# A change to a kernel

A Trainium2 kernel in raw Bass. Each change is traced through the code before it is run; then its result is given, and at the end why.

## The inputs

From the reference program:

~~~python
kernel_name = 'mk_conv_attn_hybrid_d2_conv_nhwc128_r4_65f8a1'
~~~

The reference program's inputs, by name, type and shape:

~~~text
x: float32 [8, 16, 16, 32]
L0_conv_w_in: float32 [32, 32]
L0_conv_b_in: float32 [32]
L0_conv_dw_w: float32 [3, 3, 1, 32]
L0_conv_dw_b: float32 [32]
L0_conv_ln_g: float32 [32]
L0_conv_ln_b: float32 [32]
L0_conv_w_off: float32 [32, 144]
L0_conv_b_off: float32 [144]
L0_conv_w_msk: float32 [32, 72]
L0_conv_b_msk: float32 [72]
L0_conv_w_out: float32 [32, 32]
L0_conv_b_out: float32 [32]
L1_ffn_router_w: float32 [32, 8]
L1_ffn_router_b: float32 [8]
L1_ffn_expert_w: float32 [8, 32, 32]
L1_ffn_expert_b: float32 [8, 32]
~~~

## The kernel

This version passes the check below. Parts that the changes do not touch are left out, as marked.

~~~python
from contextlib import ExitStack
import concourse.bass as bass
from concourse import mybir
F32 = mybir.dt.float32
I32 = mybir.dt.int32
ALU = mybir.AluOpType
ACT = mybir.ActivationFunctionType
AX = mybir.AxisListType.X
NI, H, W, C = 8, 16, 16, 32
P = NI * H
G, GC = 8, 4
K = 3
NP = K * K
NOFF, NMSK = 2 * NP * G, NP * G
NPROJ = NOFF + NMSK
PAD = 2 * NI
D = K
TW = 2 * K - 1
NX = 4
CHUNKS = tuple((x0, NX) for x0 in range(0, W, NX))
NCH = len(CHUNKS)
NJ = W * G
SLOTS = 3
PADY = K - 1
HP = H + 2 * PADY
VECTOR_PAIRS = ((0, 0), (1, 0), (0, 1), (0, 2), (1, 1), (1, 2))
POOL_PAIRS = ((2, 0), (2, 1), (2, 2))
PAIRS_OF_ROW = (((0, 0),), ((1, 0), (0, 1)), ((0, 2), (2, 0), (1, 1)), ((2, 1), (1, 2)), ((2, 2),))
PIECES = (((0, 2), (2, 5)), ((0, 5),), ((0, 5),), ((0, 5),), ((0, 2), (2, 4), (4, 5)))
HALVES = 2
GA = 2
GI = NI // GA
GT = GI * HALVES
NT = NI * HALVES
NE = 8
GN_EPS, CONV_EPS, LN_EPS = 1e-5, 1e-6, 1e-5
SCORE_BOUND = float(C)
LOG_EXP = "natural_log_exp_and_others"
OUT_OF_RACE = -1e30
WARM = {"start": 5, "group sums": 5, "squares": 4, "normalised": 1, "hats": 22, "layer norm": 5,
        "projection weights": 1,
        "second token norm": 2}
def bcast(ap, dim, n):
    shape = list(ap.shape)
    return ap.unsqueeze(dim).to_broadcast(shape[:dim] + [n] + shape[dim:])
def hybrid_block(nc, a, out):
    with ExitStack() as ctx:
        def sb(name, shape, dt=F32):
            return ctx.enter_context(nc.sbuf_tensor(name, shape, dt))
        def sem(name):
            return ctx.enter_context(nc.semaphore(name))
# ... lines 52 to 63 left out
        router_b_all = sb("router_b_all", [P, NE])
# ... lines 65 to 70 left out
        ones = sb("ones", [P, P])
        neg_bound = sb("neg_bound", [P, 1])
        minus_one = sb("minus_one", [P, 1])
        eps = sb("eps", [P, 2])
# ... lines 75 to 138 left out
        tok_v = sb("tok_v", [P, NT])
        tok_d = sb("tok_d", [P, NT])
        tok_r = sb("tok_r", [P, NT])
# ... lines 142 to 152 left out
        def late_part(i):
            return late[:, i * NT * C:(i + 1) * NT * C]
# ... lines 155 to 161 left out
        logit = sb("logit", [P, NT, NE])
        lsame = sb("lsame", [P, NT, NE])
        first = sb("first", [P, NT, NE])
        second = sb("second", [P, NT, NE])
        l_rest = sb("l_rest", [P, NT, NE])
        top = sb("top", [P, 7, NT])
# ... lines 168 to 174 left out
        ps = ctx.enter_context(nc.psum_tensor("ps", [P, 8, 512], F32))
        image_dram = nc.dram_tensor("image_dram", [P, W * C], F32).ap()
        x_in, vec_in, ln_in, w_in_in, b_in_in, proj_in, tok_in, late_in, img_stored, img_spread, img_in, stored = (
            sem(n) for n in ("x_in", "vec_in", "ln_in", "w_in_in", "b_in_in", "proj_in", "tok_in", "late_in",
                             "img_stored", "img_spread", "img_in", "stored"))
        pool_step, step, act_step = sem("pool_step"), sem("step"), sem("act_step")
        ones_ready, consts, conv_w_ready, w_in_ready, proj_w_ready, x_tok_ready, taps_paired, tok_less_ready, late_ready, my_made, den_ready, pool_lower_ready, pool_weighted, middle_ready, edges_ready, tok2_ready, values_ready, gate_ready, pair_summed = (
            sem(n) for n in ("ones_ready", "consts", "conv_w_ready", "w_in_ready", "proj_w_ready", "x_tok_ready", "taps_paired", "tok_less_ready", "late_ready",
                             "my_made", "den_ready", "pool_lower_ready", "pool_weighted", "middle_ready", "edges_ready", "tok2_ready", "values_ready", "gate_ready", "pair_summed"))
        (xT_done, vec_T, ln_T, x_mean, x_var, conv_done, x_proj_done, conv_T, proj_done, coef_done, image_T, flag_sum,
         taps_used, samp_T, tok_turned, tokT_done, varT_done, ln_back, scores_done, pv_done, att_done, ln2T_done, logits_done,
         gateT_done, experts_done, residual_done, bias_done) = (
            sem(n) for n in ("xT_done", "vec_T", "ln_T", "x_mean", "x_var", "conv_done", "x_proj_done", "conv_T",
                             "proj_done", "coef_done", "image_T", "flag_sum", "taps_used", "samp_T", "tok_turned",
                             "tokT_done", "varT_done", "ln_back", "scores_done", "pv_done", "att_done", "ln2T_done", "logits_done", "gateT_done",
# ... lines 190 to 206 left out
        def pbank(b, n=512, at=0):
            return ps[:, b, at:at + n]
        proj_ps = ps[:, :, :].rearrange("p b (t j) -> p (b t) j", t=2)
        CHUNK_SLOT = (12, 8, 4, 0)
        ACT_LOWER = (2, 3)
        COEF = (0, 2)
        MY = (4, 5)
        SAMPLED, SPARE = 6, 7
        PAIRED = 3
        SAMP_T = (7, 1, 2, 3)
        TOK_T, VAR_T = (5, 0), (4, 1)
        TOK_TURNED, PV = 3, 6
        SCORE = (4, 5, 6, 7, 0, 1, 2, 3)
        ATT_OUT = (5, 1)
        LN_BACK = (4, 5)
        EXPERT = (5, 3, 4, 1, 0, 3, 4, 2)
        EXPERT_ORDER = (0, 1, 2, 3, 4, 7, 5, 6)
        GATE_T = 5
        ACT_GATED = (3, 7)
        VECTOR_GATED = (0, 1, 2, 4, 5, 6)
        POOL_SUMS = ((0, 0, 2), (1, 0, 2))
        def pixels_of(ty):
            lo, hi = max(0, K - 1 - ty), min(H, H + K - 1 - ty)
            return lo, hi
        def columns_of(ch):
            x0, nx = CHUNKS[ch]
            return slice(x0 * G, (x0 + nx) * G)
        def offsets_of(ch):
            slot = CHUNK_SLOT[ch]
            return proj_ps[:, slot:slot + NX, 0:NOFF].rearrange("p x (s g) -> p x s g", g=G)
        def hats_of(ch, d):
            return hat[:, :, d, columns_of(ch)].rearrange("p s (x g) -> p x s g", g=G)
        def my_bank(i):
            return pbank(MY[i % 2], K * NJ).rearrange("p (k j) -> p k j", k=K)
        def y_weights(engine, ky, dy, dst):
            return engine.tensor_tensor(dst, prob[:, ky:NP:K, :], hat[:, NP + ky:2 * NP:K, dy, :], ALU.mult)
        def x_weights(engine, ky, dy, rows):
            return engine.tensor_tensor(prod[:, ky, dy].rearrange("p (k d) j -> p k d j", d=D), bcast(rows, 2, D),
                                        hat[:, ky:NP:K, :, :], ALU.mult)
        def coef_rows(ty, t0, t1):
            b = COEF[ty % len(COEF)]
            return ps[:, b:b + 2, :].rearrange("p b j -> p (b j)")[:, t0 * P:t1 * P]
        def pieces_ready(ty, piece):
            return sum(len(p) for p in PIECES[:ty]) + piece + 1
        sampled = pbank(SAMPLED, GC * NJ).rearrange("p (c j) -> p j c", c=GC)
        def tokens_of(t, ga, side):
            return t.rearrange("n y (b s h) c -> s (y b) n (h c)", s=2, h=HALVES)[side, :, ga * GI:(ga + 1) * GI, :]
        def on_chip(buf, ga, side):
            return buf[64 * side:64 * side + 64, ga, :, :, :].rearrange("p n h c -> p n (h c)")
        def gated_by_channel(ga, q0, q1):
            return gated[:, ga, q0:q1, :, :, :].rearrange("p q h e c -> p (q h) (e c)").rearrange("p t (c e) -> p t c e", e=NE)
# ... lines 258 to 302 left out
        def _(g):
            count = [0]
            def then(ins):
                count[0] += 1
                ins.then_inc(pool_step, 1)
                g.wait_ge(pool_step, count[0])
            def where(view, pattern, base, mult, op, fill):
                return g.affine_select(out=view, in_=view, compare_op=op, fill=fill, base=base,
                                       pattern=pattern, channel_multiplier=mult)
# ... lines 312 to 379 left out
            g.iota(pixel_no[:, :], [[1, W]], base=0, channel_multiplier=0,
                   allow_small_or_imprecise_dtypes=True).then_inc(late_ready, 1)
            for ch in range(NCH - 1):
                j = columns_of(ch)
                g.wait_ge(abs_ready, ch + 1)
                g.tensor_scalar(hat[:, :, 1, j], absoff[:, :, j], -1.0, 1.0, ALU.mult, ALU.add).then_inc(middle_ready, 1)
                if ch not in ACT_LOWER:
                    g.wait_ge(upper_ready, ch + 1)
                    g.tensor_tensor(hat[:, :, 0, j], absoff[:, :, j], hat[:, :, 2, j], ALU.subtract).then_inc(pool_lower_ready, 1)
            g.wait_ge(probs_ready, NCH)
            g.wait_ge(lower_ready, len(ACT_LOWER))
            g.wait_ge(pool_lower_ready, NCH - len(ACT_LOWER))
            g.wait_ge(upper_ready, NCH)
            def rows_for_vector(*numbers):
                for i in numbers:
                    y_weights(g, *VECTOR_PAIRS[i], my[:, VECTOR_PAIRS[i][0], VECTOR_PAIRS[i][1]]).then_inc(my_made, 1)
            def own_pair(i):
                ky, dy = POOL_PAIRS[i]
                then(y_weights(g, ky, dy, my[:, ky, dy]))
                x_weights(g, ky, dy, my[:, ky, dy]).then_inc(pool_weighted, 1)
            g.wait_ge(first_my, 1)
            rows_for_vector(1)
            g.wait_ge(last_hats, 1)
            g.wait_ge(middle_ready, NCH - 1)
            rows_for_vector(2, 3, 4)
            own_pair(0)
# ... lines 406 to 410 left out
            then(g.tensor_tensor(gen_x[:, 0, :], gen_x[:, 0, :], gen_x[:, 1, :], ALU.add))
            g.tensor_tensor(den[:, :], gen_x[:, 0, :], prob[:, 8, :], ALU.add).then_inc(den_ready, 1)
            g.wait_ge(taps_ready, pieces_ready(PAIRED, len(PIECES[PAIRED]) - 1))
            last = NI * pixels_of(PAIRED)[1]
            for tx in (0, 2):
                pair = taps[:, PAIRED % SLOTS, tx, :, 0:last]
                g.tensor_tensor(pair, pair, taps[:, PAIRED % SLOTS, tx + 1, :, 0:last], ALU.add).then_inc(taps_paired, 1)
            for ga in range(GA):
                t = slice(ga * GT, (ga + 1) * GT)
                g.tensor_scalar(tok[:, t, :].rearrange("p (h n) c -> p n h c", h=HALVES), x_tok[:, ga, :, :, :], -1.0, None,
                                ALU.add).then_inc(tok_less_ready, 1)
            for ga in range(GA):
                t = slice(ga * GT, (ga + 1) * GT)
                g.wait_ge(att_ready, ga + 1)
                g.wait_ge(tok_less_ready, ga + 1)
                g.tensor_tensor(tok2[:, t, :], att[:, t, :], tok[:, t, :], ALU.add).then_inc(tok2_ready, 1)
            g.wait_ge(rtotal_ready, 1)
            g.wait_ge(chosen, 1)
            g.tensor_tensor(gate[:, :, :], second[:, :, :], bcast(top[:, 4, :], 2, NE), ALU.mult).then_inc(gate_ready, 1)
            for ga, q0, q1 in POOL_SUMS:
                g.wait_ge(gated_ready, VECTOR_GATED.index(ga * GI + q1 - 1) + 1)
                x = gated[:, ga, q0:q1, :, :, :].rearrange("p q h e c -> p (q h) (e c)")
                for n in (NE * C // 2, NE * C // 4):
                    then(g.tensor_tensor(x[:, :, 0:n], x[:, :, 0:n], x[:, :, n:2 * n], ALU.add))
                g.tensor_tensor(moe[:, ga, q0:q1, :, :].rearrange("p q h c -> p (q h) c"), x[:, :, 0:C], x[:, :, C:2 * C],
                                ALU.add).then_inc(pair_summed, 1)
        @block.tensor
        def _(pe):
            def keep_warm(bank, n):
                for _ in range(n):
                    pe.matmul(pbank(bank, P), ident, ident, start=True, stop=True)
            pe.wait_ge(consts, 1)
            keep_warm(7, WARM["start"])
            pe.wait_ge(x_in, 2 * 16)
# ... lines 445 to 451 left out
            def over_segments(at, even, odd):
                mean = chan_mean[:, :, :].rearrange("p q c -> p (q c)")
                pe.matmul(pbank(0, NI, at), mean, even, start=True, stop=False)
                return pe.matmul(pbank(0, NI, at), mean, odd, start=False, stop=True)
# ... lines 456 to 465 left out
            keep_warm(7, WARM["normalised"])
            pe.wait_ge(conv_w_ready, 1)
            pe.wait_ge(consts, 3)
            pe.wait_ge(x_normed, 1)
            for b in range(4):
# ... lines 471 to 478 left out
            pe.transpose(pbank(5, 2), ln_rows[:, :, :].rearrange("r q c -> r (q c)"), ident[0:2, 0:2]).then_inc(ln_T, 1)
            pe.wait_ge(ones_ready, 1)
            pe.wait_ge(w_in_ready, 1)
            for c in range(GC):
# ... lines 483 to 522 left out
            def add_taps(ty, numbers, end=False):
                last = NI * pixels_of(ty)[1]
                for tx in numbers:
                    for c in range(GC):
                        ins = pe.matmul(ps[0:last, SAMPLED, c * NJ:(c + 1) * NJ], taps[:, ty % SLOTS, tx, c, 0:last], ident,
                                        start=(ty == 0 and tx == 0 and c == 0), stop=(end and tx == numbers[-1]),
                                        is_transpose=True, skip_group_check=True)
                return ins
            def add_row(ty):
                for piece, (t0, t1) in enumerate(PIECES[ty]):
                    pe.wait_ge(taps_ready, pieces_ready(ty, piece))
                    ins = add_taps(ty, range(t0, t1))
                ins.then_inc(taps_used, 1)
# ... lines 536 to 559 left out
            def centred_input(ga):
                for h in range(HALVES):
                    i = ga * GT + h * GI
                    pe.matmul(pbank(TOK_T[ga], P, h * P), x_ctok[:, i:i + GI, :], ident,
                              start=(h == 0), stop=False, skip_group_check=True)
            def tokens_channels_first(ga):
                for h in range(HALVES):
                    for side in range(2):
                        for q in range(GI):
                            ins = pe.matmul(pbank(TOK_T[ga], 64, h * P + side * 64)[q * C:(q + 1) * C, :],
                                            w_out_c[:, 2 * side + h, :], sampT[:, ga * GI + q, :, :], start=False,
                                            stop=(h == HALVES - 1 and side == 1), skip_group_check=True)
                ins.then_inc(tokT_done, 1)
            def variance(ga):
                pe.wait_ge(late_ready, 1)
                pe.wait_ge(sqT_ready, ga + 1)
                pe.matmul(pbank(VAR_T[ga], HALVES * P), same_quad[:, :, :], sqT[:, ga, :], start=True, stop=True).then_inc(varT_done, 1)
            pe.wait_ge(x_proj_ready, 1)
            pe.wait_ge(x_ctok_ready, GA)
            centred_input(0)
            for b in range(4):
# ... lines 581 to 596 left out
            def add_conv(ga):
                for side in range(2):
                    out_ps = ps[64 * side:64 * side + 64, PV + ga, 0:GT * C].rearrange("p (h n c) -> p h n c", h=HALVES, n=GI)
                    for n in range(GI):
                        pe.matmul(out_ps[:, :, n, :], sampT[:, ga * GI + n, :, :],
                                  w_out_bd[:, 2 * side:2 * side + 2, :], start=False, stop=False, skip_group_check=True)
            def channels_first(bank, src, ga):
                for h in range(HALVES):
                    i = ga * GT + h * GI
                    t = pe.transpose(pbank(bank, P, h * P), src[:, i:i + GI, :], ident)
                return t
            def scores(ga):
                pe.wait_ge(lnT_ready, ga + 1)
                for q in range(GI):
                    if SCORE[ga * GI + q] == TOK_TURNED:
                        pe.wait_ge(tok_centred, 1)
                    for h in range(HALVES):
                        ins = pe.matmul(pbank(SCORE[ga * GI + q], 2 * P, h * 2 * P), lnT[q * C:(q + 1) * C, ga, h, :],
                                        lnT[q * C:(q + 1) * C, ga, :, :], start=True, stop=True)
                    if q % 2 == 1:
                        ins.then_inc(scores_done, 1)
            def values_back():
                pe.wait_ge(exp_done, 1)
                for ga in range(GA):
                    for h in range(HALVES):
                        ins = pe.transpose(pbank(LN_BACK[ga], P, h * P), lnT[:, ga, h, :], ident)
                    ins.then_inc(ln_back, 1)
            def weighted(ga):
                pe.wait_ge(exp_done, 2 + ga)
                pe.wait_ge(values_ready, ga + 1)
                for h in range(HALVES):
                    for q in range(GI):
                        ins = pe.matmul(ps[q * C:(q + 1) * C, PV + ga, 0:HALVES * P], tok_q[:, ga * GT + h * GI + q, :],
                                        probs[:, ga * GI + q, h, :], start=(h == 0), stop=(h == HALVES - 1))
                ins.then_inc(pv_done, 1)
            def att_to_tokens(ga):
                pe.wait_ge(first_attT_ready if ga == 0 else attT_ready, 1)
                pe.wait_ge(values_ready, GA)
                for h in range(HALVES):
                    ins = pe.matmul(pbank(ATT_OUT[ga], P + GI, h * (P + GI)), attT[:, ga, h * P:(h + 1) * P], ident_sums[:, :],
                                    start=True, stop=True)
                ins.then_inc(att_done, 1)
            def router(ga):
                pe.wait_ge(ln2T_ready, ga + 1)
                for h in range(HALVES):
                    ins = pe.matmul(pbank(PV + ga, GI * NE, h * GI * NE), ln2T[:, ga, h, :], router_bd[:, :, :],
                                    start=True, stop=True)
                ins.then_inc(logits_done, 1)
            def residual(ga):
                pe.wait_ge(tok2_ready, ga + 1)
                pe.wait_ge(logits_kept, ga + 1)
                pe.matmul(pbank(PV + ga, GT * C), ident, tok2[:, ga * GT:(ga + 1) * GT, :], start=True, stop=False,
                          skip_group_check=True)
            def turn_gates():
                pe.wait_ge(gate_ready, 1)
                pe.wait_ge(gated_ready, 1)
                for ga in range(GA):
                    ins = pe.transpose(ps[0:GT * NE, GATE_T, ga * P:(ga + 1) * P], gate[:, ga * GT:(ga + 1) * GT, :], ident)
                ins.then_inc(gateT_done, 1)
            def chosen_bias(ga):
                pe.wait_ge(gateT_ready, 1)
                return pe.matmul(pbank(PV + ga, GT * C), gateT[:, ga, :], expert_b_bd[:, :, :], start=False, stop=(ga == 1),
                                 skip_group_check=True)
            def total(ga, q0, q1):
                return pbank(PV + ga, GT * C).rearrange("p (h q c) -> p h q c", h=HALVES, q=GI)[:, :, q0:q1, :]
            def experts(n):
                ga, q = n // GI, n % GI
                if n in (5, 6):
                    pe.wait_ge(gated_ready, n - 3)
                for h in range(HALVES):
                    ins = pe.matmul(pbank(EXPERT[n], NE * C, h * NE * C), ln2T[q * C:(q + 1) * C, ga, h, :],
                                    expert4[q * C:(q + 1) * C, :, :], start=True, stop=True)
                ins.then_inc(experts_done, 1)
            scores(0)
            scores(1)
            values_back()
            weighted(0)
            att_to_tokens(0)
            weighted(1)
            pe.wait_ge(tok2_centred, 1)
            channels_first(2, tok_c, 0).then_inc(ln2T_done, 1)
            att_to_tokens(1)
            pe.wait_ge(late_ready, 5)
            router(0)
            keep_warm(EXPERT[1], WARM["second token norm"])
            pe.wait_ge(tok2_centred, 2)
            pe.wait_ge(ln2T_ready, 1)
            channels_first(2, tok_c, 1).then_inc(ln2T_done, 1)
            keep_warm(EXPERT[1], 1)
            router(1)
            for n in EXPERT_ORDER[:3]:
                experts(n)
            residual(0)
# ... lines 690 to 698 left out
            chosen_bias(1).then_inc(bias_done, 1)
            pe.wait_ge(pair_summed, 1)
            pe.wait_ge(vector_summed, 2)
            pe.matmul(total(0, 0, GI), ident, moe[:, 0].rearrange("p q h c -> p h q c"), start=False, stop=True,
                      skip_group_check=True).then_inc(residual_done, 1)
        @block.scalar
        def _(act):
            count = [0]
            def then(ins):
                count[0] += 1
                ins.then_inc(act_step, 1)
                act.wait_ge(act_step, count[0])
            def inv_sqrt(dst, log, src, epsilon, scale):
                then(act.activation(log, src, ACT.Ln, bias=epsilon, scale=scale))
                return act.activation(dst, log, ACT.Exp, scale=-0.5)
# ... lines 714 to 717 left out
            act.preload_act_table_set(LOG_EXP)
            act.wait_ge(consts, 2)
            act.wait_ge(vec_T, 1)
            for xi in range(4):
# ... lines 722 to 725 left out
            act.wait_ge(vec_cols_ready, 1)
            act.wait_ge(ones_ready, 1)
            act.activation(conv_bias[:, :], ones[0:C, :], ACT.Copy, scale=vec_cols[0:C, 0:1]).then_inc(vec_cols_ready, 1)
            act.wait_ge(x_var, 1)
            inv_sqrt(gn_rstd[:, :], gn_ln[:, :], pbank(0, NI, 64), eps[:, 0:1], 1.0).then_inc(gn_rstd_ready, 1)
            act.wait_ge(conv_done, 1)
            act.activation(c_sq[:, :], pbank(2), ACT.Square).then_inc(conv_squared, 1)
# ... lines 733 to 747 left out
            def exponentials(ch):
                act.wait_ge(logits_read, ch + 1)
                act.activation(prob[:, :, columns_of(ch)], prob[:, :, columns_of(ch)], ACT.Exp).then_inc(probs_ready, 1)
            def magnitudes(ch):
                act.activation(absoff[:, :, columns_of(ch)].rearrange("p s (x g) -> p x s g", g=G), offsets_of(ch),
                               ACT.Abs).then_inc(abs_ready, 1)
            def lower_hats(ch):
                act.activation(hats_of(ch, 0), offsets_of(ch), ACT.Relu, scale=-1.0).then_inc(lower_ready, 1)
# ... lines 756 to 766 left out
            def keep_rows(i):
                ky, dy = VECTOR_PAIRS[i]
                act.wait_ge(my_made, i)
                if i >= 2:
                    act.wait_ge(vector_weighted, i - 1)
                act.activation(my_bank(i), my[:, ky, dy], ACT.Copy).then_inc(my_ready, 1)
# ... lines 773 to 775 left out
            act.activation(x_proj[:, :].rearrange("p (j c) -> p c j", c=GC), pbank(SPARE).rearrange("p (c j) -> p c j", c=GC),
                           ACT.Copy).then_inc(x_proj_ready, 1)
            act.wait_ge(middle_ready, NCH - 1)
            act.wait_ge(last_hats, 1)
            act.activation(absoff[:, :, :], absoff[:, :, :], ACT.Relu,
                           bias=minus_one[:, :], accum_out=over_all[:, :]).then_inc(over_ready, 1)
            keep_rows(5)
            act.wait_ge(x_tok_ready, 1)
            for ga in range(GA):
                for h in range(HALVES):
# ... lines 786 to 789 left out
            act.wait_ge(x_mean_ready, 1)
            act.activation(x_mean_tok[:, :], x_mean_tok[:, :], ACT.Copy, scale=-1.0 / C).then_inc(x_mean_ready, 1)
            act.wait_ge(x_mean_ready, 2)
            for ga in range(GA):
# ... lines 794 to 802 left out
            def squares_channels_first(ga):
                act.wait_ge(tokT_done, ga + 1)
                act.activation(sqT[:, ga, :], pbank(TOK_T[ga], HALVES * P), ACT.Square).then_inc(sqT_ready, 1)
            def deviation_channels_first(ga):
                act.wait_ge(varT_done, ga + 1)
                inv_sqrt(rT[:, ga, :], rT[:, ga, :], pbank(VAR_T[ga], HALVES * P), eps[:, 0:1], 1.0 / C).then_inc(rT_ready, 1)
            def squares(ga, centred, squared):
                g = slice(ga * GT, (ga + 1) * GT)
                act.wait_ge(centred, ga + 1)
                act.activation(tok_q[:, g, :], tok_c[:, g, :], ACT.Square).then_inc(squared, 1)
            def deviation(ga, summed, times, ready):
                g = slice(ga * GT, (ga + 1) * GT)
                act.wait_ge(summed, times)
                inv_sqrt(tok_r[:, g], tok_d[:, g], tok_v[:, g], eps[:, 0:1], 1.0 / C).then_inc(ready, 1)
            def exp_scores(n0, n1):
                act.wait_ge(scores_done, n1 // 2)
                b = SCORE[n0]
                act.activation(probs[:, n0:n1, :, :].rearrange("p n h s -> p (n h s)"),
                               ps[:, b:b + n1 - n0, :].rearrange("p b j -> p (b j)"), ACT.Exp, bias=neg_bound[:, :]).then_inc(exp_done, 1)
            def keep_attT():
                act.wait_ge(pv_done, GA)
                act.activation(attT[:, 1, :], pbank(PV + 1, HALVES * P), ACT.Copy).then_inc(attT_ready, 1)
            def keep_ln2T(ga):
                act.wait_ge(ln2T_done, ga + 1)
                act.activation(ln2T[:, ga, :, :].rearrange("p h t -> p (h t)"), pbank(2, 2 * P), ACT.Copy
                               ).then_inc(ln2T_ready, 1)
            def gate_experts(n, h):
                ga, q = n // GI, n % GI
                act.wait_ge(experts_done, EXPERT_ORDER.index(n) + 1)
                for e in range(NE):
                    ins = act.activation(gated_by_channel(ga, q, q + 1)[:, h, :, e], pbank(EXPERT[n], C, (h * NE + e) * C), ACT.Copy,
                                         scale=gate_s[:, ga * GT + h * GI + q, e:e + 1])
                return ins
            def keep_gateT():
                act.wait_ge(gateT_done, 1)
                act.activation(gateT[:, :, :].rearrange("p a j -> p (a j)"), ps[0:GT * NE, GATE_T, 0:GA * P], ACT.Copy
                               ).then_inc(gateT_ready, 1)
            for ga in range(GA):
                squares_channels_first(ga)
            for ga in range(GA):
                deviation_channels_first(ga)
            exp_scores(0, 2)
            exp_scores(2, 4)
            exp_scores(4, 8)
            keep_attT()
            squares(0, tok2_centred, tok2_squared)
            keep_ln2T(0)
            deviation(0, tok2_summed, 1, tok2_rstd_ready)
            squares(1, tok2_centred, tok2_squared)
            keep_ln2T(1)
            deviation(1, tok2_summed, 2, tok2_rstd_ready)
            act.wait_ge(gap_ready, 1)
            act.activation(top[:, 2, :], top[:, 1, :], ACT.Exp).then_inc(gap_exp, 1)
            act.wait_ge(gate_s_ready, 1)
            gate_experts(3, 0)
            keep_gateT()
            gate_experts(3, 1).then_inc(act_gated, 1)
            gate_experts(7, 0)
            gate_experts(7, 1).then_inc(act_gated, 1)
            act.wait_ge(residual_done, 1)
# ... lines 863 to 870 left out
        def _(v):
            count = [0]
            def then(ins):
                count[0] += 1
                ins.then_inc(step, 1)
                v.wait_ge(step, count[0])
            v.wait_ge(consts, 1)
            then(v.tensor_reduce(same_channel[:, :], ident.rearrange("p (q c) -> p c q", c=C), AX, ALU.add))
            v.tensor_scalar(chan_mean[:, :, :], bcast(same_channel[:, :], 1, 4), 1.0 / 8, None, ALU.mult).then_inc(chan_mean_ready, 1)
            v.tensor_scalar(centring[:, :], same_channel[:, :], -1.0 / C, None, ALU.add).then_inc(centring_ready, 1)
            v.wait_ge(xT_done, 1)
            xT = pbank(4).rearrange("p (b y n) -> p b y n", b=4, n=NI)
# ... lines 883 to 899 left out
            v.wait_ge(conv_squared, 1)
            v.tensor_reduce(c_sum[:, :], c_sq[:, :].rearrange("p (x c) -> p x c", c=C), AX, ALU.add).then_inc(conv_summed, 1)
            v.wait_ge(conv_rstd_ready, 1)
            v.tensor_tensor(c_norm[:, :].rearrange("p (x c) -> p x c", c=C),
# ... lines 904 to 906 left out
            v.wait_ge(b_in_in, 16)
            v.wait_ge(edges_ready, 1)
            v.tensor_tensor(image, pbank(3).rearrange("p (c j) -> p c j", c=GC), bcast(b_in_cols[:, :], 2, P),
                            ALU.add).then_inc(image_ready, 1)
            def mask_logits(ch):
                slot = CHUNK_SLOT[ch]
                v.wait_ge(proj_done, ch + 1)
                logits = proj_ps[:, slot:slot + NX, NOFF:NPROJ]
                lm = l_max[:, columns_of(ch)].rearrange("p (x g) -> p x g", g=G)
                then(v.tensor_reduce(lm, logits.rearrange("p x (s g) -> p x g s", g=G), AX, ALU.max))
                v.tensor_tensor(prob[:, :, columns_of(ch)].rearrange("p s (x g) -> p x s g", g=G),
                                logits.rearrange("p x (s g) -> p x s g", g=G), bcast(lm, 2, NP),
                                ALU.subtract).then_inc(logits_read, 1)
            def upper_hats(ch):
                v.tensor_scalar(hats_of(ch, 2), offsets_of(ch), 0.0, None, ALU.max).then_inc(upper_ready, 1)
            def products(ty):
                v.wait_ge(coef_done, ty + 1)
                if ty >= SLOTS:
                    v.wait_ge(taps_used, ty - SLOTS + 1)
                y0, y1 = pixels_of(ty)
                for t0, t1 in PIECES[ty]:
                    v.tensor_tensor(taps[:, ty % SLOTS, t0:t1, :, y0 * NI:y1 * NI],
                                    bcast(coef_rows(ty, t0, t1).rearrange("p (t j) -> p t j", j=P)[:, :, y0 * NI:y1 * NI], 2, GC),
                                    images[:, t0:t1, :, ty + y0:ty + y1, :].rearrange("p t c y n -> p t c (y n)"),
                                    ALU.mult).then_inc(taps_ready, 1)
            def weights(i):
                if i > 0:
                    v.wait_ge(my_ready, i)
                x_weights(v, *VECTOR_PAIRS[i], my_bank(i)).then_inc(vector_weighted, 1)
# ... lines 936 to 988 left out
                def nearness(coords, number):
                    v.tensor_scalar(gen_d, coords[:, :, :], number, 1.0, ALU.subtract, ALU.add)
                    v.drain()
                    v.tensor_scalar(gen_q, gen_d, -1.0, 2.0, ALU.mult, ALU.add)
                    v.drain()
                    v.tensor_tensor(gen_d, gen_d, gen_q, ALU.min)
                    v.drain()
# ... lines 996 to 1023 left out
            for b in (1, 3):
                v.wait_ge(samp_T, b + 1)
                v.tensor_copy(sampT[:, :, :, b].rearrange("p n y -> p y n"),
                              pbank(SAMP_T[b], P).rearrange("p (y n) -> p y n", n=NI)).then_inc(sampT_copied, 1)
            def group(ga):
                return slice(ga * GT, (ga + 1) * GT)
            def sum_squares(ga, squared):
                v.wait_ge(squared, ga + 1)
                return v.tensor_reduce(tok_v[:, group(ga)], tok_q[:, group(ga), :], AX, ALU.add)
            def keep_tokT(ga):
                v.wait_ge(sqT_ready, ga + 1)
                v.tensor_copy(tok_cT[:, ga, :], pbank(TOK_T[ga], HALVES * P)).then_inc(tokT_kept, 1)
            def normalise(ga):
                v.wait_ge(rT_ready, ga + 1)
                v.tensor_tensor(lnT[:, ga, :, :].rearrange("p h t -> p (h t)"), pbank(TOK_T[ga], HALVES * P), rT[:, ga, :],
                                ALU.mult).then_inc(lnT_ready, 1)
            def values(ga):
                v.wait_ge(ln_back, ga + 1)
                v.tensor_scalar(tok_q[:, group(ga), :].rearrange("p t c -> p (t c)"), pbank(LN_BACK[ga], GT * C), 1.0, None,
                                ALU.add).then_inc(values_ready, 1)
            keep_tokT(0)
            keep_tokT(1)
# ... lines 1046 to 1051 left out
            def attended(ga):
                g = group(ga)
                v.wait_ge(att_done, ga + 1)
                o = pbank(ATT_OUT[ga], HALVES * (P + GI)).rearrange("p (h t) -> p h t", h=HALVES)
                inverse = att_r[:, g].rearrange("p (h n) -> p h n", h=HALVES)
                then(v.reciprocal(inverse, o[:, :, P:P + GI]))
                v.scalar_tensor_tensor(out=att[:, g, :].rearrange("p (h n) c -> p h n c", h=HALVES),
                                       in0=o[:, :, 0:P].rearrange("p h (n c) -> p h n c", n=GI), scalar=float(C),
                                       in1=bcast(inverse, 3, C), op0=ALU.mult, op1=ALU.mult).then_inc(att_ready, 1)
                v.wait_ge(att_ready, ga + 1)
                v.scalar_tensor_tensor(out=tok_c[:, g, :], in0=att[:, g, :], scalar=-1.0, in1=tok_c[:, g, :],
                                       op0=ALU.add, op1=ALU.add).then_inc(tok2_centred, 1)
            def logits(ga):
                g = group(ga)
                v.wait_ge(logits_done, ga + 1)
                v.wait_ge(tok2_rstd_ready, ga + 1)
                v.tensor_tensor(logit[:, g, :], pbank(PV + ga, GT * NE).rearrange("p (t e) -> p t e", e=NE),
                                bcast(tok_r[:, g], 2, NE), ALU.mult).then_inc(logits_kept, 1)
                v.wait_ge(logits_kept, ga + 1)
                then(v.tensor_tensor(logit[:, g, :], logit[:, g, :], bcast(router_b_all[:, :], 1, GT), ALU.add))
            def choose():
                best, gap, e, total, rtotal, mark, scaled = (top[:, i, :] for i in range(7))
                marks = lsame[:, :, :]
                then(v.tensor_reduce(best, logit[:, :, :], AX, ALU.max))
                then(v.tensor_tensor(l_rest[:, :, :], logit[:, :, :], bcast(best, 2, NE), ALU.subtract))
                then(v.scalar_tensor_tensor(out=marks, in0=l_rest[:, :, :], scalar=0.0, in1=bcast(priority[:, :], 1, NT),
                                            op0=ALU.is_equal, op1=ALU.mult))
                then(v.tensor_reduce(mark, marks, AX, ALU.max))
                then(v.tensor_tensor(first[:, :, :], marks, bcast(mark, 2, NE), ALU.is_equal))
                then(v.scalar_tensor_tensor(out=l_rest[:, :, :], in0=first[:, :, :], scalar=OUT_OF_RACE,
                                            in1=l_rest[:, :, :], op0=ALU.mult, op1=ALU.add))
                v.tensor_reduce(gap, l_rest[:, :, :], AX, ALU.max).then_inc(gap_ready, 1)
                v.wait_ge(gap_ready, 1)
                then(v.tensor_tensor(marks, l_rest[:, :, :], bcast(gap, 2, NE), ALU.is_equal))
                then(v.tensor_tensor(marks, marks, bcast(priority[:, :], 1, NT), ALU.mult))
                v.tensor_reduce(mark, marks, AX, ALU.max)
                v.wait_ge(gap_exp, 1)
                then(v.tensor_scalar(total, e, 1.0, None, ALU.add))
                v.reciprocal(rtotal, total).then_inc(rtotal_ready, 1)
                then(v.tensor_tensor(second[:, :, :], marks, bcast(mark, 2, NE), ALU.is_equal))
                v.wait_ge(rtotal_ready, 1)
                v.tensor_tensor(scaled, rtotal, tok_r[:, :], ALU.mult)
                then(v.tensor_tensor(second[:, :, :], second[:, :, :], bcast(e, 2, NE), ALU.mult))
                v.tensor_tensor(second[:, :, :], first[:, :, :], second[:, :, :], ALU.add).then_inc(chosen, 1)
                v.wait_ge(chosen, 1)
                v.tensor_tensor(gate_s[:, :, :], second[:, :, :], bcast(scaled, 2, NE), ALU.mult).then_inc(gate_s_ready, 1)
                v.wait_ge(gate_s_ready, 1)
            def gated_experts(n):
                ga, q = n // GI, n % GI
                by_image = gate_s[:, group(ga), :].rearrange("p (h q) e -> p q h e", h=HALVES)
                v.wait_ge(experts_done, EXPERT_ORDER.index(n) + 1)
                v.tensor_tensor(gated[:, ga, q, :, :, :], pbank(EXPERT[n]).rearrange("p (h e c) -> p h e c", h=HALVES, e=NE),
                                bcast(by_image[:, q, :, :], 3, C), ALU.mult).then_inc(gated_ready, 1)
            v.wait_ge(pv_done, 1)
            v.tensor_copy(attT[:, 0, :], pbank(PV, HALVES * P)).then_inc(first_attT_ready, 1)
            attended(0)
            sum_squares(0, tok2_squared).then_inc(tok2_summed, 1)
            attended(1)
            v.wait_ge(late_ready, 5)
            logits(0)
            sum_squares(1, tok2_squared).then_inc(tok2_summed, 1)
            logits(1)
            choose()
            def sum_experts(n):
                ga, q = n // GI, n % GI
                by_channel = gated[:, ga, q, :, :, :].rearrange("p h e c -> p h c e")
                if n in ACT_GATED:
                    v.wait_ge(act_gated, ACT_GATED.index(n) + 1)
                    by_channel = gated_by_channel(ga, q, q + 1)
                else:
                    v.wait_ge(gated_ready, VECTOR_GATED.index(n) + 1)
                v.tensor_reduce(moe[:, ga, q, :, :], by_channel, AX, ALU.add).then_inc(vector_summed, 1)
            gated_experts(0)
            gated_experts(1)
# ... lines 1126 to 1133 left out
            v.wait_ge(vector_summed, 4)
            v.wait_ge(pair_summed, len(POOL_SUMS))
            v.wait_ge(bias_done, 1)
            v.tensor_tensor(result[:, 1].rearrange("p q h c -> p h q c"),
                            pbank(PV + 1, GT * C).rearrange("p (h q c) -> p h q c", h=HALVES, q=GI),
                            moe[:, 1].rearrange("p q h c -> p h q c"), ALU.add).then_inc(last_result_ready, 1)
_ARGS = {"x": "x", "L0_conv_w_in": "w_in", "L0_conv_b_in": "b_in", "L0_conv_dw_w": "dw_w",
# ... lines 1141 to 1144 left out
def kernel(**inputs):
# ... lines 1146 to 1150 left out
    for name, short in _ARGS.items():
        arr = np.ascontiguousarray(inputs[name])
        arrays[f"in_{short}"] = arr
        aps[short] = nc.dram_tensor(f"in_{short}", arr.shape, F32, kind="ExternalInput").ap()
    out = nc.dram_tensor("out_dram", (NI, H, W, C), F32, kind="ExternalOutput").ap()
# ... lines 1156 to 1158 left out
~~~

## The check

Each version is built for the chip and then run in the instruction-level simulator with its race detector on. The run must end, and the outputs must be finite and agree with the reference within bounds. A version can fail by a data race, a semaphore race, a deadlock, NaN or inf, wrong values, a read of memory that it has not written, or a refusal by the build. The simulator fills memory that was never written with NaN and refuses most reads of bytes that still belong to an earlier tile.

## Change 1, to the kernel above

~~~diff
--- before.py
+++ after.py
@@ -178,9 +178,9 @@
             sem(n) for n in ("x_in", "vec_in", "ln_in", "w_in_in", "b_in_in", "proj_in", "tok_in", "late_in",
                              "img_stored", "img_spread", "img_in", "stored"))
         pool_step, step, act_step = sem("pool_step"), sem("step"), sem("act_step")
-        ones_ready, consts, conv_w_ready, w_in_ready, proj_w_ready, x_tok_ready, taps_paired, tok_less_ready, late_ready, my_made, den_ready, pool_lower_ready, pool_weighted, middle_ready, edges_ready, tok2_ready, values_ready, gate_ready, pair_summed = (
+        ones_ready, consts, conv_w_ready, w_in_ready, proj_w_ready, x_tok_ready, taps_paired, tok_less_ready, late_ready, my_made, den_ready, pool_lower_ready, pool_weighted, middle_ready, edges_ready, tok2_ready, values_ready, scaled_ready, gate_ready, pair_summed = (
             sem(n) for n in ("ones_ready", "consts", "conv_w_ready", "w_in_ready", "proj_w_ready", "x_tok_ready", "taps_paired", "tok_less_ready", "late_ready",
-                             "my_made", "den_ready", "pool_lower_ready", "pool_weighted", "middle_ready", "edges_ready", "tok2_ready", "values_ready", "gate_ready", "pair_summed"))
+                             "my_made", "den_ready", "pool_lower_ready", "pool_weighted", "middle_ready", "edges_ready", "tok2_ready", "values_ready", "scaled_ready", "gate_ready", "pair_summed"))
         (xT_done, vec_T, ln_T, x_mean, x_var, conv_done, x_proj_done, conv_T, proj_done, coef_done, image_T, flag_sum,
          taps_used, samp_T, tok_turned, tokT_done, varT_done, ln_back, scores_done, pv_done, att_done, ln2T_done, logits_done,
          gateT_done, experts_done, residual_done, bias_done) = (
@@ -425,6 +425,7 @@
                 g.wait_ge(tok_less_ready, ga + 1)
                 g.tensor_tensor(tok2[:, t, :], att[:, t, :], tok[:, t, :], ALU.add).then_inc(tok2_ready, 1)
             g.wait_ge(rtotal_ready, 1)
+            g.tensor_tensor(top[:, 6, :], top[:, 4, :], tok_r[:, :], ALU.mult).then_inc(scaled_ready, 1)
             g.wait_ge(chosen, 1)
             g.tensor_tensor(gate[:, :, :], second[:, :, :], bcast(top[:, 4, :], 2, NE), ALU.mult).then_inc(gate_ready, 1)
             for ga, q0, q1 in POOL_SUMS:
@@ -621,14 +622,16 @@
                     for h in range(HALVES):
                         ins = pe.transpose(pbank(LN_BACK[ga], P, h * P), lnT[:, ga, h, :], ident)
                     ins.then_inc(ln_back, 1)
-            def weighted(ga):
-                pe.wait_ge(exp_done, 2 + ga)
+            def weighted(pair):
+                ga = pair // 2
+                pe.wait_ge(exp_done, max(GI // 2, pair + 1))
                 pe.wait_ge(values_ready, ga + 1)
                 for h in range(HALVES):
-                    for q in range(GI):
+                    for q in (2 * pair % GI, 2 * pair % GI + 1):
                         ins = pe.matmul(ps[q * C:(q + 1) * C, PV + ga, 0:HALVES * P], tok_q[:, ga * GT + h * GI + q, :],
                                         probs[:, ga * GI + q, h, :], start=(h == 0), stop=(h == HALVES - 1))
-                ins.then_inc(pv_done, 1)
+                if pair % 2 == 1:
+                    ins.then_inc(pv_done, 1)
             def att_to_tokens(ga):
                 pe.wait_ge(first_attT_ready if ga == 0 else attT_ready, 1)
                 pe.wait_ge(values_ready, GA)
@@ -644,7 +647,7 @@
                 ins.then_inc(logits_done, 1)
             def residual(ga):
                 pe.wait_ge(tok2_ready, ga + 1)
-                pe.wait_ge(logits_kept, ga + 1)
+                pe.wait_ge(logits_kept, 1)
                 pe.matmul(pbank(PV + ga, GT * C), ident, tok2[:, ga * GT:(ga + 1) * GT, :], start=True, stop=False,
                           skip_group_check=True)
             def turn_gates():
@@ -671,16 +674,17 @@
             scores(1)
             values_back()
             weighted(0)
+            weighted(1)
+            weighted(2)
             att_to_tokens(0)
-            weighted(1)
+            weighted(3)
+            att_to_tokens(1)
             pe.wait_ge(tok2_centred, 1)
             channels_first(2, tok_c, 0).then_inc(ln2T_done, 1)
-            att_to_tokens(1)
+            keep_warm(EXPERT[1], WARM["second token norm"])
             pe.wait_ge(late_ready, 5)
             router(0)
-            keep_warm(EXPERT[1], WARM["second token norm"])
             pe.wait_ge(tok2_centred, 2)
-            pe.wait_ge(ln2T_ready, 1)
             channels_first(2, tok_c, 1).then_inc(ln2T_done, 1)
             keep_warm(EXPERT[1], 1)
             router(1)
@@ -810,10 +814,9 @@
                 g = slice(ga * GT, (ga + 1) * GT)
                 act.wait_ge(centred, ga + 1)
                 act.activation(tok_q[:, g, :], tok_c[:, g, :], ACT.Square).then_inc(squared, 1)
-            def deviation(ga, summed, times, ready):
-                g = slice(ga * GT, (ga + 1) * GT)
-                act.wait_ge(summed, times)
-                inv_sqrt(tok_r[:, g], tok_d[:, g], tok_v[:, g], eps[:, 0:1], 1.0 / C).then_inc(ready, 1)
+            def deviation():
+                act.wait_ge(tok2_summed, GA)
+                inv_sqrt(tok_r[:, :], tok_d[:, :], tok_v[:, :], eps[:, 0:1], 1.0 / C).then_inc(tok2_rstd_ready, 1)
             def exp_scores(n0, n1):
                 act.wait_ge(scores_done, n1 // 2)
                 b = SCORE[n0]
@@ -843,16 +846,19 @@
                 deviation_channels_first(ga)
             exp_scores(0, 2)
             exp_scores(2, 4)
-            exp_scores(4, 8)
+            exp_scores(4, 6)
+            exp_scores(6, 8)
             keep_attT()
             squares(0, tok2_centred, tok2_squared)
             keep_ln2T(0)
-            deviation(0, tok2_summed, 1, tok2_rstd_ready)
             squares(1, tok2_centred, tok2_squared)
             keep_ln2T(1)
-            deviation(1, tok2_summed, 2, tok2_rstd_ready)
+            deviation()
             act.wait_ge(gap_ready, 1)
             act.activation(top[:, 2, :], top[:, 1, :], ACT.Exp).then_inc(gap_exp, 1)
+            act.wait_ge(gap_exp, 1)
+            then(act.activation(top[:, 3, :], top[:, 2, :], ACT.Ln, bias=ones[:, 0:1]))
+            act.activation(top[:, 4, :], top[:, 3, :], ACT.Exp, scale=-1.0).then_inc(rtotal_ready, 1)
             act.wait_ge(gate_s_ready, 1)
             gate_experts(3, 0)
             keep_gateT()
@@ -1061,16 +1067,16 @@
                 v.wait_ge(att_ready, ga + 1)
                 v.scalar_tensor_tensor(out=tok_c[:, g, :], in0=att[:, g, :], scalar=-1.0, in1=tok_c[:, g, :],
                                        op0=ALU.add, op1=ALU.add).then_inc(tok2_centred, 1)
-            def logits(ga):
-                g = group(ga)
-                v.wait_ge(logits_done, ga + 1)
-                v.wait_ge(tok2_rstd_ready, ga + 1)
-                v.tensor_tensor(logit[:, g, :], pbank(PV + ga, GT * NE).rearrange("p (t e) -> p t e", e=NE),
-                                bcast(tok_r[:, g], 2, NE), ALU.mult).then_inc(logits_kept, 1)
-                v.wait_ge(logits_kept, ga + 1)
-                then(v.tensor_tensor(logit[:, g, :], logit[:, g, :], bcast(router_b_all[:, :], 1, GT), ALU.add))
+            def logits():
+                v.wait_ge(logits_done, GA)
+                v.wait_ge(tok2_rstd_ready, 1)
+                v.tensor_tensor(logit[:, :, :].rearrange("p (a t) e -> p a t e", a=GA),
+                                ps[:, PV:PV + GA, 0:GT * NE].rearrange("p a (t e) -> p a t e", e=NE),
+                                bcast(tok_r[:, :].rearrange("p (a t) -> p a t", a=GA), 3, NE), ALU.mult).then_inc(logits_kept, 1)
+                v.wait_ge(logits_kept, 1)
+                then(v.tensor_tensor(logit[:, :, :], logit[:, :, :], bcast(router_b_all[:, :], 1, NT), ALU.add))
             def choose():
-                best, gap, e, total, rtotal, mark, scaled = (top[:, i, :] for i in range(7))
+                best, gap, e, _, _, mark, scaled = (top[:, i, :] for i in range(7))
                 marks = lsame[:, :, :]
                 then(v.tensor_reduce(best, logit[:, :, :], AX, ALU.max))
                 then(v.tensor_tensor(l_rest[:, :, :], logit[:, :, :], bcast(best, 2, NE), ALU.subtract))
@@ -1084,16 +1090,13 @@
                 v.wait_ge(gap_ready, 1)
                 then(v.tensor_tensor(marks, l_rest[:, :, :], bcast(gap, 2, NE), ALU.is_equal))
                 then(v.tensor_tensor(marks, marks, bcast(priority[:, :], 1, NT), ALU.mult))
-                v.tensor_reduce(mark, marks, AX, ALU.max)
+                then(v.tensor_reduce(mark, marks, AX, ALU.max))
+                then(v.tensor_tensor(second[:, :, :], marks, bcast(mark, 2, NE), ALU.is_equal))
                 v.wait_ge(gap_exp, 1)
-                then(v.tensor_scalar(total, e, 1.0, None, ALU.add))
-                v.reciprocal(rtotal, total).then_inc(rtotal_ready, 1)
-                then(v.tensor_tensor(second[:, :, :], marks, bcast(mark, 2, NE), ALU.is_equal))
-                v.wait_ge(rtotal_ready, 1)
-                v.tensor_tensor(scaled, rtotal, tok_r[:, :], ALU.mult)
                 then(v.tensor_tensor(second[:, :, :], second[:, :, :], bcast(e, 2, NE), ALU.mult))
                 v.tensor_tensor(second[:, :, :], first[:, :, :], second[:, :, :], ALU.add).then_inc(chosen, 1)
                 v.wait_ge(chosen, 1)
+                v.wait_ge(scaled_ready, 1)
                 v.tensor_tensor(gate_s[:, :, :], second[:, :, :], bcast(scaled, 2, NE), ALU.mult).then_inc(gate_s_ready, 1)
                 v.wait_ge(gate_s_ready, 1)
             def gated_experts(n):
@@ -1105,12 +1108,11 @@
             v.wait_ge(pv_done, 1)
             v.tensor_copy(attT[:, 0, :], pbank(PV, HALVES * P)).then_inc(first_attT_ready, 1)
             attended(0)
-            sum_squares(0, tok2_squared).then_inc(tok2_summed, 1)
             attended(1)
+            for ga in range(GA):
+                sum_squares(ga, tok2_squared).then_inc(tok2_summed, 1)
             v.wait_ge(late_ready, 5)
-            logits(0)
-            sum_squares(1, tok2_squared).then_inc(tok2_summed, 1)
-            logits(1)
+            logits()
             choose()
             def sum_experts(n):
                 ga, q = n // GI, n % GI
~~~

### Trace

1. The hunks in order.
- Semaphores: `scaled_ready` is added between `values_ready` and `gate_ready`, in both the target list and the name list.
- Pool: a new `top[:, 6, :] = top[:, 4, :] * tok_r`, which increments `scaled_ready`.
- PE `weighted`: split from two groups into four pairs, touching banks 6 and 7, `exp_done` and `pv_done`.
- PE `residual`: waits for `logits_kept` 1 for both groups.
- PE order: `att_to_tokens(1)` and the warm matmuls on bank 3 move earlier, and a direct `ln2T_ready` wait goes.
- Act: `deviation` becomes one call over all 16 columns. `exp_scores(4, 8)` becomes two calls. A Ln and an Exp now write rows 3 and 4 of `top`.
- Vector: `logits` becomes one call over banks 6 and 7. `choose` loses total, reciprocal and scaled, and waits for `scaled_ready`. The square sums move after `attended(1)`.

2. Do names and semaphores pair up? Both lists gain the name at the same place, so no later name shifts. One more semaphore is small against the 256 on the core, of which some are reserved, although part of the list is left out.

3. Do the pairs cover the same products? GI = 4.
- Pair 0 gives ga 0, q 0 and 1. Pair 1 gives ga 0, q 2 and 3.
- Pair 2 gives ga 1, q 4 % 4 = 0 and 1. Pair 3 gives ga 1, q 2 and 3.
- Each q has its own quadrant `q*C:(q+1)*C`, with `start` at h 0 and an accumulate at h 1. The Trainium skill's PSUM page says that a first matmul clears only the bank in the quadrants it writes, so pair 1 does not disturb pair 0.
- `pv_done` rises at pairs 1 and 3, reaching 1 and 2 as the readers expect.

4. Are the probabilities ready, and are the banks free? Act increments `exp_done` four times, for n 0-2, 2-4, 4-6 and 6-8. The PE waits are 2, 2, 3 and 4.
- Pair 0 needs n 0 and 1, but writes bank 6, which held SCORE[2]. The wait for 2 covers `exp_scores(2, 4)`, the reader of banks 6 and 7.
- Pair 2 reads probs 4 and 5 after 3 and writes bank 7, already released. Pair 3 reads 6 and 7 after 4.
- The new Act calls need `scores_done` 6//2 = 3 and 8//2 = 4. Their bases are SCORE[4] = 0 and SCORE[6] = 2, so banks 0,1 and then 2,3. Pairs of scores increment four times in total. The counts agree.

5. Can Vector's copy of bank 6 meet a PE write? `v.wait_ge(pv_done, 1)` precedes it. PE goes on with pair 2 in bank 7, and `att_to_tokens(0)` in bank 5 waits for `first_attT_ready`. Bank 6 is next written by `router(0)`, after that wait. Act's copy of bank 7 waits for `pv_done` 2, and `att_to_tokens(1)` waits for `attT_ready` before the later `router(1)`. No collision.

6. `att_to_tokens(0)` writes bank 5, last read by `values(1)`; `pe.wait_ge(values_ready, GA)` closes that. `att_to_tokens(1)` writes bank 1, last read by `exp_scores(4, 6)`; pair 2 has waited for 3. The move of group 1 ahead of `tok2_centred` 1 cannot form a cycle: `keep_attT` stands before `squares(0)` in Act, and needs only `pv_done` 2.

7. Does the earlier `keep_warm(EXPERT[1], ...)` hit a live bank? EXPERT[1] = 3, whose last reader is `exp_scores(6, 8)`. Pair 3 waited for `exp_done` 4. The same wait frees bank 2 for `channels_first(2, tok_c, 0)`.

8. The removed wait protected bank 2 while `keep_ln2T(0)` reads it. `router(0)` comes before the second transpose and begins with `pe.wait_ge(ln2T_ready, ga + 1)`, that is 1. The overwrite is still behind that wait.

9. Do the square sums lose an ordering? `tok_q` group 0 is overwritten by `squares(0)` after `keep_attT` waited for `pv_done` 2, so every weighted matmul that reads `tok_q` is complete. Vector sums group 0 after `tok2_squared` 1 and group 1 after 2. Act's deviation waits for `tok2_summed` 2 and reads all 16 columns. Its Ln passes through `then` before the Exp reads `tok_d`. Before deviation, Act's `keep_ln2T(1)` needs `ln2T_done` 2; PE needs `tok2_centred` 2 from `attended(1)`, which does not depend on the sums. There is no cycle.

10. The joined logits: the output is [128, 2, 8, 8], `ps[:, 6:8, 0:64]` splits to [128, 2, 8, 8], and `tok_r` as [128, 2, 8] is broadcast at dimension 3 to the same shape. That is three free dimensions, as the vector page's three 3-D patterns permit. Only one input is in PSUM, and each later dimension steps along a partition, across banks. Column order a*8+t matches `group(ga)`. It waits for `logits_done` 2 and `tok2_rstd_ready` 1.

11. Is a single `logits_kept` enough for the residuals? The one increment follows reads of both banks, so `residual(0)` on bank 6 and `residual(1)` on bank 7 may both start after 1. Experts in banks 5, 3 and 4 do not touch the joined read. PE lines 690 to 698 are left out, so any further wait there cannot be checked.

12. The new Act chain: row 2 gets e = exp(gap); `act.wait_ge(gap_exp, 1)` precedes Ln(e + 1) into row 3, `then` precedes Exp(-row 3) into row 4. The result is 1/(1+e). The gap is at most 0, so the Ln input is between 1 and 2. The bias `ones[:, 0:1]` is a [P,1] operand; Act waited for `ones_ready` earlier and used `ones` as a source of ones. Its fill line is left out. Both functions lie in the preloaded set, and the skill's measured exp error of up to 165 ULP is small for a gate applied after selection.

13. Is Pool's `tok_r` read ordered? Pool waits only for `rtotal_ready`. But the `tok_r` Exp signalled `tok2_rstd_ready`, Vector waited for it in `logits`, Vector later raised `gap_ready`, and Act waited for that before the chain ending in `rtotal_ready`. The order is transitive, with completion increments. Row 4 comes from the increment itself. Pool operands are all SBUF, legal for that engine. Its next operation reads row 4 and `second`, not row 6, and waits for `chosen`.

14. In `choose`, the mark reduction is now followed by its own `then`, so the comparison into `second` reads a finished `mark`. The multiply by e waits for `gap_exp` 1, and also follows the comparison's `then`. The add gives `chosen`. Then `scaled_ready` covers row 6 before `gate_s`. Does Pool need `chosen` first? It issues scaled before its wait for `chosen`, so there is no loop. Nothing writes `second` after `chosen`, leaving Pool's and Vector's reads safe.

15. The riskiest new access is Pool's read of `tok_r` behind only `g.wait_ge(rtotal_ready, 1)`; it is closed by Act's `act.wait_ge(gap_ready, 1)` after Vector's wait for `tok2_rstd_ready`. The bank 2 reuse is closed by `router(0)`'s wait. No fault has been found in the printed lines. What remains is the unprinted waits around the residuals. The forecast is that the version passes.

Verdict before the run: it passes the check (chance of passing: 90 in 100).

### Result

The version passed the check. It also gave the right result on a Trainium2 chip.

## Why change 1 passed

A near version failed with a data race:

~~~text
PsumBankConflict: PSUM bank conflict (core 0): PE WRITE(ps) and the earlier Activation READ(ps) both use PSUM bank 6, partitions 0-31, and nothing orders them: the earlier instruction is Activation instruction #78 and engine PE is only synchronized with Activation instructions through #77.
Prior Instruction I-889 : ACT Activation wait:S[scores_done]>=2 out=[dt.float32@image_all_set+1024:[[8192, 128], [1, 1024]]] in=[dt.float32@ps_set+3072:[[4096, 128], [1, 1024]], dt.float32@neg_bound_set:[[1, 128], [1, 1]], 1, 0] func=ActivationFunctionType.Exp  update:S[exp_done]++1
[cut]
~~~

From that version to this one:

~~~diff
--- before.py
+++ after.py
@@ -625,5 +625,5 @@
             def weighted(pair):
                 ga = pair // 2
-                pe.wait_ge(exp_done, pair + 1)
+                pe.wait_ge(exp_done, max(GI // 2, pair + 1))
                 pe.wait_ge(values_ready, ga + 1)
                 for h in range(HALVES):
~~~

The easiest place to break is the first `weighted` pair. It multiplies `probs` 0 and 1, so `exp_done` 1 would cover its data. Its output, however, goes to bank `PV` = 6, which still holds SCORE[2]. `exp_scores(2, 4)`, the second increment of `exp_done`, reads banks 6 and 7.

The line `pe.wait_ge(exp_done, max(GI // 2, pair + 1))` gives waits 2, 2, 3 and 4. Pair 0 therefore starts only after that read. Pair 2 writes bank 7 after 3.

The near version had `pe.wait_ge(exp_done, pair + 1)`, so pair 0 waited for 1. Its message names a PE write against the Activation read I-889 in bank 6, partitions 0-31. I-889 waits for `scores_done` 2 and starts at ps element 3072, which is 6 × 512. PE was synchronized only through Activation #77, while the read is #78. The write is likely the q = 0 matmul of pair 0; the message gives no id for it.

The rule is in the message and in the Trainium skill's PSUM page: two engines must not use one bank and quadrant at the same time. The order itself comes from the code.

The trace in hindsight. Step 4 decided it: it noticed that pair 0 needs only `probs` 0 and 1, yet writes a bank that `exp_scores(2, 4)` still reads, and closed this with the wait for 2. The near version's message confirms that reading. Step 15 ranks Pool's `tok_r` read as the riskiest access instead of this bank, though step 4 had it covered.

Steps 2, 11 and 12 rested in part on left-out lines: the remaining semaphores, the PE lines around the residuals, and the fill of `ones`. The passing run settles those doubts for the simulator, and the chip gave the right result too.

To carry over. When a matmul group is split so that its parts start after an earlier semaphore count, check that count against the last reader of the PSUM bank that the part writes, as well as against the data it reads.
